# A change to a kernel

A Trainium2 kernel in Tile. Each change is traced through the code before it is run; then its result is given, and at the end why.

## The inputs

From the reference program:

~~~python
kernel_name = 'mk_decoder_preln_d4_seqx_r8_fec6e7'
~~~

The reference program's inputs, by name, type and shape:

~~~text
x: float32 [8, 256, 128]
ctx_1024: float32 [8, 512, 128]
mask_SxS2_bf1: bool [256, 512]
mask_BxS2_ik0: int32 [8, 512]
L0_attn_w_qkv: float32 [128, 3072]
L0_attn_w_out: float32 [1024, 128]
L0_attn_b_out: float32 [128]
L0_xattn_Wq: float32 [128, 128]
L0_xattn_bq: float32 [128]
L0_xattn_Wk: float32 [128, 128]
L0_xattn_bk: float32 [128]
L0_xattn_Wv: float32 [128, 128]
L0_xattn_bv: float32 [128]
L0_xattn_Wo: float32 [128, 128]
L0_xattn_bo: float32 [128]
L0_ffn_gate_w: float32 [8, 128]
L0_ffn_w13_weight: float32 [8, 512, 128]
L0_ffn_w2_weight: float32 [8, 128, 256]
L1_attn_Wq: float32 [128, 128]
L1_attn_bq: float32 [128]
L1_attn_Wk: float32 [128, 128]
L1_attn_bk: float32 [128]
L1_attn_Wv: float32 [128, 128]
L1_attn_bv: float32 [128]
L1_xattn_Wq: float32 [128, 128]
L1_xattn_bq: float32 [128]
L1_xattn_Wk: float32 [128, 128]
L1_xattn_bk: float32 [128]
L1_xattn_Wv: float32 [128, 128]
L1_xattn_bv: float32 [128]
L1_ffn_W_r: float32 [128, 128]
L1_ffn_W_k: float32 [128, 128]
L1_ffn_W_v: float32 [128, 128]
L1_ffn_mu_r: float32 [128]
L1_ffn_mu_k: float32 [128]
L2_attn_W_qkv: float32 [128, 384]
L2_attn_b_qkv: float32 [384]
L2_attn_W_proj: float32 [128, 128]
L2_attn_b_proj: float32 [128]
L2_xattn_Wq: float32 [128, 128]
L2_xattn_bq: float32 [128]
L2_xattn_Wk: float32 [128, 128]
L2_xattn_bk: float32 [128]
L2_xattn_Wv: float32 [128, 128]
L2_xattn_bv: float32 [128]
L2_xattn_Wo: float32 [128, 128]
L2_xattn_bo: float32 [128]
L2_ffn_clip_x: float32 [1]
L2_ffn_clip_down: float32 [1]
L2_ffn_w_gate: float32 [352, 128]
L2_ffn_w_up: float32 [352, 128]
L2_ffn_w_down: float32 [128, 352]
L3_attn_W_q: float32 [128, 128]
L3_attn_b_q: float32 [128]
L3_attn_W_k: float32 [128, 128]
L3_attn_b_k: float32 [128]
L3_attn_W_v: float32 [128, 128]
L3_attn_b_v: float32 [128]
L3_attn_W_o: float32 [128, 128]
L3_attn_b_o: float32 [128]
L3_xattn_Wq: float32 [128, 128]
L3_xattn_Wk: float32 [128, 128]
L3_xattn_Wv: float32 [128, 128]
L3_xattn_Wo: float32 [128, 128]
L3_xattn_Wg: float32 [128, 128]
L3_xattn_bg: float32 [128]
L3_ffn_qweights: int32 [6, 128, 128]
L3_ffn_scales: float32 [6, 128, 8]
L3_ffn_biases: float32 [6, 128]
L3_ffn_lora_a: float32 [6, 32, 128]
L3_ffn_lora_b: float32 [6, 128, 32]
L3_ffn_ln_gamma: float32 [3, 128]
L3_ffn_ln_beta: float32 [3, 128]
~~~

## The kernel

This version passes the check below. Parts that the changes do not touch are left out, as marked.

~~~python
import math
from contextlib import ExitStack
from types import SimpleNamespace
import numpy as np
import concourse.bass as bass
import concourse.tile as tile
from concourse import bass_isa, mybir
from concourse._compat import with_exitstack
from concourse.masks import make_identity
F32 = mybir.dt.float32
BF16 = mybir.dt.bfloat16
F32R = mybir.dt.float32r
I32 = mybir.dt.int32
U8 = mybir.dt.uint8
AF = mybir.ActivationFunctionType
ALU = mybir.AluOpType
AX = mybir.AxisListType
PSUM = bass.MemoryType.PSUM
P = 128
B, S, SK, D = 8, 256, 512, 128
H, DH = 16, 8
NT = B * S // P
NEG = -1.0e30
VW = DH + 1
TOP = 96
FLOOR = -1.0e20
ROUND = 12582912.0
EPS = 1e-5
ALL = (
    "L0_attn", "L0_xattn", "L0_ffn", "L1_attn", "L1_xattn", "L1_ffn",
    "L2_attn", "L2_xattn", "L2_ffn", "L3_attn", "L3_xattn", "L3_ffn",
)
OFFS = (0, 1, 2, 4, 8, 16, 32, 64, 128)
def _heads(w):
    return w.reshape(-1, 8, 2, DH).transpose(0, 2, 3, 1).reshape(-1, P)
def _col(v):
    return v.reshape(-1, 1)
def _chunks(w, n):
    out = np.zeros((n * P, w.shape[1]), np.float32)
    out[: w.shape[0]] = w
    return out.reshape(n, P, -1).transpose(1, 0, 2).reshape(P, -1)
def _rope_tables():
    ar = np.arange(0, DH, 2, dtype=np.float32)
    theta = (np.float32(1.0) / (np.power(np.float32(10000.0), ar) / np.float32(DH))).astype(np.float32)
    at = (np.arange(B, dtype=np.float32)[:, None] * theta[None, :]).astype(np.float32)
    cos, sin = np.cos(at), np.sin(at)
    one = np.concatenate([cos, cos, -sin, sin], -1).astype(np.float32)
    return np.broadcast_to(one.reshape(1, -1), (P, B * 16))
def _before(n):
    return np.broadcast_to(np.tril(np.ones((n, n), np.float32), -1).reshape(1, -1), (P, n * n))
def _fenwick():
    seen = np.arange(P)[:, None] >= np.array(OFFS)[None, :]
    return np.where(seen, 0.0, NEG).astype(np.float32)
def _weights(a):
    def mha(wq, wk, wv, wo, bq, bk):
        return {
            "wq": _heads(wq), "wk": _heads(wk), "wv": wv, "wo": wo,
            "bq": _heads(bq.reshape(1, -1)).T, "bk": _heads(bk.reshape(1, -1)).T,
        }
# ... lines 60 to 92 left out
    }
    w["L2_attn"] = {"wqkv": g("L2_attn_W_qkv"), "wo": g("L2_attn_W_proj"), "fenwick": _fenwick()}
    p = "L2_ffn_"
    w["L2_ffn"] = {
# ... lines 97 to 100 left out
    p = "L3_ffn_"
    fill = lambda m: np.concatenate([m.reshape(32, -1), np.zeros((96, m.size // 32), np.float32)], 0)
    w["L3_ffn"] = {
        "scales": g(p + "scales").transpose(1, 0, 2).reshape(P, -1),
        "bias": g(p + "biases").T,
        "la": fill(g(p + "lora_a").transpose(1, 0, 2)),
        "lb": fill(g(p + "lora_b").transpose(2, 0, 1)),
        "gamma": g(p + "ln_gamma").T, "beta": g(p + "ln_beta").T,
    }
# ... lines 110 to 114 left out
    w["L1_xattn"]["bv"] = wide(g("L1_xattn_bv"))
    w["L2_attn"]["b"], w["L2_attn"]["bo"] = wide(g("L2_attn_b_qkv")), wide(g("L2_attn_b_proj"))
    for p in ("L0_xattn", "L2_xattn"):
        w[p]["bv"], w[p]["bo"] = _col(g(p + "_bv")), wide(g(p + "_bo"))
# ... lines 119 to 139 left out
def _norm(E, b, engine=None):
    nc = E.nc
    st = E.ln.tile([P, 2, 6], F32, name="ln_st")
    mv = E.ln.tile([P, 2, 2], F32, name="ln_mv")
# ... lines 144 to 146 left out
    rstd = E.ln.tile([P, 2], F32, name="ln_rstd")
    nc.gpsimd.tensor_scalar(rstd, mv[:, :, 1], EPS, None, ALU.add)
    nc.gpsimd.tensor_tensor(rstd, rstd, E.neg_half[:, :2], ALU.pow)
    z = E.ln.tile([P, 2, D], F32, name="ln_z")
# ... lines 151 to 155 left out
def _normed(E, b, z, psum, turn_over=None):
    ps = psum.tile([P, 2, D], F32, tag="g", name="ln_ps")
    for q in range(2):
        if turn_over:
            turn_over(ps[:, q, :], z[:, q, :])
        else:
            E.nc.tensor.transpose(ps[:, q, :], z[:, q, :], E.ident)
    E.nc.scalar.copy(E.xt(b), ps.rearrange("p q t -> p (q t)"))
def _layer_norm(E, b, psum):
    _normed(E, b, _norm(E, b), psum)
def _pipeline(n, first, second, lag=1):
    for i in range(n + lag):
        if i < n:
            first(i)
        if i >= lag:
            second(i - lag)
def _l0_attn(E, ctx):
    nc, W = E.nc, E.w("L0_attn")
    wk = ctx.enter_context(E.tc.tile_pool(name="la", bufs=2))
    one = ctx.enter_context(E.tc.tile_pool(name="la1", bufs=1))
    pw = ctx.enter_context(E.tc.tile_pool(name="la_pw", bufs=2, space=PSUM))
    pg = ctx.enter_context(E.tc.tile_pool(name="la_pg", bufs=3, space=PSUM))
    scale = 64 ** -0.5
    cts = []
    for i in range(2):
        ct = one.tile([P, 8, P], F32, name=f"la_ct{i}")
        nc.gpsimd.memset(ct, 0.0)
        cts.append(ct)
    st = {}
    fills = E.heads.fills()
    def softmaxes(b):
        next(fills, lambda: None)()
        E.pre_add(b, W("bo"))
        qs = wk.tile([P, 2, 16, 64], F32, name="la_q")
        for q in range(2):
            ps = pw.tile([P, 16, 64], F32, tag="w", name="la_qps")
# ... lines 192 to 194 left out
                    flat[:, n * 512 : n * 512 + 512], E.xt(b)[:, q * P : q * P + P],
                    W("wq")[:, n * 512 : n * 512 + 512], start=True, stop=True,
                )
            mx = wk.tile([P, 16], F32, name="la_mx")
            nc.vector.tensor_reduce(mx, ps, AX.X, ALU.max)
            e = qs[:, q, :, :]
            nc.vector.tensor_tensor(e, ps, mx.unsqueeze(2).to_broadcast([P, 16, 64]), ALU.subtract)
            nc.scalar.activation(e, e, AF.Exp, scale=scale)
            sm = wk.tile([P, 16], F32, name="la_sm")
            nc.vector.tensor_reduce(sm, e, AX.X, ALU.add)
            nc.vector.reciprocal(sm, sm)
            nc.gpsimd.tensor_tensor(e, e, sm.unsqueeze(2).to_broadcast([P, 16, 64]), ALU.mult)
        ek = wk.tile([P, 8, S], F32, name="la_ek")
        sums = wk.tile([P, 8], F32, name="la_sums")
        nmx = wk.tile([P, 8], F32, name="la_nmx")
        for c2 in range(4):
            ps = pg.tile([P, 2, S], F32, tag="g", name="la_kps")
            for j in range(2):
                c = 2 * c2 + j
                nc.tensor.matmul(ps[:, j, :], W("wk")[:, c * P : c * P + P], E.xt(b), start=True, stop=True)
            nc.vector.tensor_reduce(nmx[:, 2 * c2 : 2 * c2 + 2], ps, AX.X, ALU.max, negate=True)
            for j in range(2):
                c = 2 * c2 + j
                nc.scalar.activation(
                    ek[:, c, :], ps[:, j, :], AF.Exp, bias=nmx[:, c : c + 1], accum_out=sums[:, c : c + 1]
                )
        nc.vector.reciprocal(sums, sums)
        st[b] = qs, ek, sums
    def combine(b):
        qs, ek, sums = st.pop(b)
        ks = one.tile([P, 2, 8, P], F32, name="la_k")
        for q in range(2):
            for h in range(2):
                ps = pg.tile([P, 4, P], F32, tag="g", name="la_tps")
                for c in range(4):
                    nc.tensor.transpose(ps[:, c, :], ek[:, 4 * h + c, q * P : q * P + P], E.ident)
                if h:
                    nc.scalar.copy(ks[:, q, 4 * h : 4 * h + 4, :], ps)
                else:
                    nc.vector.tensor_copy(ks[:, q, 4 * h : 4 * h + 4, :], ps)
        ct = cts[b % 2]
        qf = qs.rearrange("p q (c h) d -> p q c (h d)", h=2)
        ps = pw.tile([P, 8, P], F32, tag="w", name="la_cps")
        for c in range(8):
            for q in range(2):
                nc.tensor.matmul(ps[:, c, :], ks[:, q, c, :], qf[:, q, c, :], start=q == 0, stop=q == 1)
        for r in (slice(0, 64), slice(64, 128)):
            nc.vector.tensor_tensor(
                ct[r, :, r], ps[r, :, r], sums[r, :].unsqueeze(2).to_broadcast([64, 8, 64]), ALU.mult
            )
        ps = pw.tile([P, 8, P], F32, tag="w", name="la_gps")
        for c in range(8):
            nc.tensor.matmul(ps[:, c, :], ct[:, c, :], W("wo")[:, c * P : c * P + P], start=True, stop=True)
        gs = one.tile([P, 8, P], F32, name="la_g")
        nc.scalar.copy(gs, ps)
        ps = pg.tile([P, P], F32, tag="g", name="la_mps")
        for c in range(8):
            nc.tensor.matmul(ps, W("wvt")[:, c * P : c * P + P], gs[:, c, :], start=c == 0, stop=c == 7)
        m = wk.tile([P, P], F32, name="la_m")
        nc.vector.tensor_copy(m, ps)
        ps = pg.tile([P, 2, P], F32, tag="g", name="la_yps")
        for q in range(2):
            nc.tensor.matmul(ps[:, q, :], E.xt(b)[:, q * P : q * P + P], m, start=True, stop=True)
        E.add(b, ps)
        _layer_norm(E, b, pg)
        if b == 5:
            E.draining()
    _pipeline(B, softmaxes, combine)
class _Heads:
    def __init__(self, E, ctx):
        self.E, nc = E, E.nc
        one = ctx.enter_context(E.tc.tile_pool(name="hd", bufs=1, side="right"))
        self.g = ctx.enter_context(E.tc.tile_pool(name="hd_g", bufs=1, space=PSUM, side="right"))
        self.one = one
        self.q, self.k, self.v = [], [], []
        for i in range(2):
            self.v.append(one.tile([P, SK // P, H * VW + 32 - VW], F32, name=f"mh_v{i}"))
            self.k.append(one.tile([P, H // 2, SK], F32R, name=f"mh_k{i}"))
            self.q.append(one.tile([P, H, S], F32R, name=f"mh_q{i}"))
        self.made = 0
    def fills(self):
        fill = self.E.nc.gpsimd.memset
        for q, k, v in zip(self.q, self.k, self.v):
            yield lambda: fill(k[64:, :, :].bitcast(F32), 0.0)
            yield lambda: fill(k[TOP : TOP + 2, :, :].bitcast(F32), 1.0)
            yield lambda: (fill(q.bitcast(F32), 0.0), fill(v, 1.0))
    def third(self, ctx):
        pool = ctx.enter_context(self.E.tc.tile_pool(name="hd3", bufs=1))
        q = pool.tile([P, H, S], F32R, name="mh_q2")
        self.E.nc.gpsimd.memset(q.bitcast(F32), 0.0)
        self.q.insert(0, q)
    def begin(self, layer, keys, bias=True):
        E, nc, W = self.E, self.E.nc, self.E.w(layer)
        self.layer, self.keys, self.bias = layer, keys, bias
        self.n = keys(0).shape[1]
        self.ready = {}
        if bias:
            ps = self.g.tile([P, D], F32, tag="g", name="mh_bps")
            bvt = self.one.tile([P, D], F32, tag="bvt", name="mh_bvt")
            nc.gpsimd.tensor_copy(bvt, W("bv").to_broadcast([P, D]))
            nc.tensor.matmul(ps, bvt, W("wo"), start=True, stop=True)
            self.row = self.one.tile([P, D], F32, tag="row", name="mh_row")
            nc.vector.tensor_tensor(self.row, ps, W("bo"), ALU.add)
    def steps(self, b):
        E, nc, W, n = self.E, self.E.nc, self.E.w(self.layer), self.n
        i, at = self.made % 2, n * (self.made // 2 % (SK // n))
        q, k = self.q.pop(0), self.k[i][:, :, at : at + n]
        self.q.append(q)
        v = self.v[i][:, at // P : (at + n) // P, :]
        self.made += 1
        got = {}
        def project(what, src, m):
            ps = self.g.tile([P, m], F32, tag="g", name=f"mh_{what}ps")
            self.mm(ps, W("w" + what), src, start=True, stop=True)
            full = self.one.tile([P, m], F32, tag=f"{what}f", name=f"mh_{what}f")
            nc.scalar.activation(full, ps, AF.Identity, bias=W("b" + what))
            parts = self.one.tile([P, 2, m], F32R, tag=f"{what}p", name=f"mh_{what}p")
            nc.gpsimd.tensor_copy(parts[:, 0, :], full)
            nc.gpsimd.tensor_tensor(parts[:, 1, :], full, parts[:, 0, :], ALU.subtract)
            got[what] = parts.bitcast(F32)
        def spread_k(j):
            to = k[:64, :, :].bitcast(F32).rearrange("(a j) s n -> j a s n", j=4)
            nc.sync.dma_start(to[j], got["k"][:, (0, 1, 0, 1)[j], :])
        def spread_q(r, j):
            to = q[32 * r : 32 * r + 32, r::2, :].bitcast(F32).rearrange("(d j) s n -> j d s n", j=4)
            nc.sync.dma_start(to[j], got["q"][64 * r : 64 * r + 64, (0, 0, 1, 1)[j], :])
        def values():
            ps = self.g.tile([P, n // P, D], F32, tag="g", name="mh_vps")
            for c in range(n // P):
                self.mm(ps[:, c, :], self.keys(b)[:, c * P : c * P + P], W("wv"), start=True, stop=True)
            to = v[:, :, : H * VW].rearrange("p k (h d) -> p k h d", d=VW)
            nc.scalar.copy(to[:, :, :, :DH], ps.rearrange("p k (h d) -> p k h d", d=DH))
        def rest():
            if self.bias:
                E.pre_add(b, self.row)
            self.ready[b] = SimpleNamespace(q=q, k=k, v=v)
        two = lambda f, g: lambda: (f(), g())
        spread = [lambda j=j: spread_k(j) for j in range(4)]
        spread += [lambda r=r, j=j: spread_q(r, j) for j in range(4) for r in range(2)]
        early = [lambda: project("k", self.keys(b), n), lambda: project("q", E.xt(b), S), rest]
        return early, [two(*spread[i : i + 2]) for i in range(0, 12, 2)], values
    def mm(self, *a, **kw):
        return self.E.tc.keep_in_program_order(self.E.nc.tensor.matmul(*a, **kw))
    def turn_over(self, out, in_):
        return self.E.tc.keep_in_program_order(self.E.nc.tensor.transpose(out, in_, self.E.ident))
    def first(self):
        early, spread, values = self.steps(0)
        for f in early + spread + [values]:
            f()
def _heads_attention(E, ctx, causal=False, mask=None, key_bias=None, gate=False):
    hd, nc, W = E.heads, E.nc, E.w(E.heads.layer)
    n, ready = hd.n, hd.ready
    nk = n // P
    scale = DH ** -0.5
    masked = mask is not None or key_bias is not None
    lag = 12 if causal else 8
    slow = 2 if causal else 1
    wk = ctx.enter_context(E.tc.tile_pool(name="mh", bufs=2))
    sm = ctx.enter_context(E.tc.tile_pool(name="mhs", bufs=4))
    pe = ctx.enter_context(E.tc.tile_pool(name="mhe", bufs=4 if causal else 6))
    pg = hd.g
    ps_a = ctx.enter_context(E.tc.tile_pool(name="mh_pa", bufs=3, space=PSUM))
    ps_b = ctx.enter_context(E.tc.tile_pool(name="mh_pb", bufs=2, space=PSUM))
    mm = hd.mm
    turn_over = hd.turn_over
    todo = {}
    now = [0]
    def later(steps, f):
        todo.setdefault(now[0] + steps, []).append(f)
    units, extras = {}, {}
    def maxima(t):
        b, h = divmod(t, H)
        if h == 0 and key_bias:
            extras[b] = key_bias(b)
        if h % 4 == 0:
            u = units[t // 4] = SimpleNamespace(r=ready[b], es={}, extra=extras.get(b))
            u.nm = sm.tile([P, 3 if causal else 2, 4], F32, name="mh_nm")
        u = units[t // 4]
        q, k = u.r.q[:TOP, h, :], u.r.k[:TOP, h // 2, :]
        if causal:
            ps = ps_a.tile([P, 3, P], F32, tag="a", name="mh_sps")
            if u.extra:
                mm(ps, E.ident16, u.extra[0], start=True, stop=False, skip_group_check=True)
            else:
                mm(
                    ps[:, 0::2, :], E.ident16, E.later.unsqueeze(1).to_broadcast([P, 2, P]),
# ... lines 381 to 388 left out
        for c in range(2):
            ps = ps_a.tile([P, n], F32, tag="a", name="mh_sps")
# ... lines 391 to 394 left out
    def turn(i):
# ... lines 396 to 402 left out
        hi = sm.tile([P, 2, 4], F32R, name="mh_hi")
        nc.gpsimd.tensor_copy(hi, nm)
        u.nx = sm.tile([P, 2, 2, 4], F32, name="mh_nx")
        nc.gpsimd.tensor_copy(u.nx[:, :, 0, :], hi)
        nc.gpsimd.tensor_tensor(u.nx[:, :, 1, :], nm, hi, ALU.subtract)
    def turned(i):
        u = units[i]
        ps = pg.tile([P, 2, P], F32, tag="g", name="mh_mps")
        for c in range(2):
            turn_over(ps[:8, c, :], u.nx[:, c, :, :].rearrange("p a h -> p (a h)"))
        m = sm.tile([8, S], F32R, name="mh_m")
        nc.scalar.copy(m, ps[:8].rearrange("p c q -> p (c q)"))
        h0 = 4 * (i % 4)
        nc.scalar.dma_start(u.r.q[TOP : TOP + 2, h0 : h0 + 4, :].bitcast(F32), m.bitcast(F32))
    def exps(t):
        u, h = units[t // 4], t % H
        if causal:
            if h % 2:
                return
            ps = ps_b.tile([P, 2, 512], F32, tag="b", name="mh_bsps")
            for j in range(2):
                if u.extra:
                    mm(ps[:, j, :384], E.ident16, u.extra[1], start=True, stop=False, skip_group_check=True)
                else:
                    mm(
                        ps[:, j, :].rearrange("p (i q) -> p i q", q=P)[:, 0:3:2, :], E.later,
# ... lines 429 to 437 left out
            e = pe.tile([P, 2, 384], F32, tag="e", name="mh_e")
# ... lines 439 to 442 left out
        ps = ps_b.tile([P, nk, S], F32, tag="b", name="mh_bsps")
# ... lines 444 to 454 left out
        e = pe.tile([P, nk, S], F32, tag="e", name="mh_e")
# ... lines 456 to 459 left out
    if gate:
        gp = ctx.enter_context(E.tc.tile_pool(name="mhg", bufs=2))
    def gate_of(b):
        ps = pg.tile([P, 2, D], F32, tag="g", name="mh_gps")
        for c in range(2):
            mm(ps[:, c, :], E.xt(b)[:, c * P : c * P + P], W("wg"), start=True, stop=True)
        gates[b] = gp.tile([P, 2, D], F32, name="mh_gates")
        nc.vector.tensor_tensor(gates[b], ps, W("bg").unsqueeze(1).to_broadcast([P, 2, D]), ALU.add)
        nc.scalar.activation(gates[b], gates[b], AF.Sigmoid)
    def combine(i):
        u = units.pop(i)
        b, u4 = divmod(i, 4)
        ops = ps_a.tile([P, S], F32, tag="a", name="mh_ops")
# ... lines 473 to 480 left out
        if u4 % 2 == 0:
            osbs[b] = wk.tile([P, 2, S], F32, name="mh_osb")
# ... lines 483 to 485 left out
    def divide(b, s2):
        if s2 == 0:
            outs[b] = wk.tile([P, 2, 4, 4, DH], F32, name="mh_o")
        osb = osbs.pop(b)
        ps = pg.tile([P, 2, 2, 4, 32], F32, tag="g", name="mh_otps")
# ... lines 491 to 493 left out
        rs = wk.tile([P, 2, 2, 4], F32, name="mh_rs")
        if key_bias is not None:
            nc.vector.tensor_scalar(rs, ps[:, :, :, :, DH], 1e-30, None, ALU.max)
            nc.vector.reciprocal(rs, rs)
        else:
            nc.vector.reciprocal(rs, ps[:, :, :, :, DH])
        for q in range(2):
# ... lines 501 to 509 left out
    def finish(b):
        o = outs.pop(b).rearrange("p q s r d -> p q (s r d)")
        ps = pg.tile([P, 2, P], F32, tag="g", name="mh_ctps")
        for q in range(2):
            turn_over(ps[:, q, :], o[:, q, :])
        ot = wk.tile([P, 2, P], F32, name="mh_ot")
        nc.scalar.copy(ot, ps)
        later(slow, lambda: project_out(b, ot))
    def project_out(b, ot):
        ps = pg.tile([P, 2, D], F32, tag="g", name="mh_yps")
        for q in range(2):
            mm(ps[:, q, :], ot[:, q, :], W("wo"), start=True, stop=True)
        E.add(b, ps)
        z = _norm(E, b, nc.gpsimd)
        later(3 * slow, lambda: normed(b, z))
    def normed(b, z):
        _normed(E, b, z, pg, turn_over)
    free = lag + 4
    t, end = 0, H * B + lag + 4
    while t < end or todo:
        now[0] = t
        b, h = divmod(t, H)
        if b + 1 < B:
            if h == 0:
                early, spread, values = hd.steps(b + 1)
            if 2 <= h < 5:
                early[h - 2]()
            if 0 <= h - (5 if causal else 8) < 6:
                spread[h - (5 if causal else 8)]()
            if h == 13:
                values()
        if gate and b < B and h == 6:
            gate_of(b)
        if t < H * B:
            maxima(t)
            if t % 4 == 3:
                turn(t // 4)
        if t % 4 == 1 and 4 < t < H * B + 2:
            turned(t // 4 - 1)
        if 0 <= t - lag < H * B:
            exps(t - lag)
        c = t - lag - 4
        if c % 4 == 0 and 0 <= c < H * B:
            combine(c // 4)
        for f in todo.pop(t, ()):
# ... lines 555 to 558 left out
def _l0_xattn(E, ctx):
    nc = E.nc
    pool = ctx.enter_context(E.tc.tile_pool(name="msk", bufs=1))
    m = pool.tile([P, 2, SK], BF16, name="mask_b")
    mt = pool.tile([P, 4, S], BF16, name="mask_t")
    with E.tc.tile_pool(name="msk_raw", bufs=1) as rp, E.tc.tile_pool(name="msk_ps", bufs=2, space=PSUM) as pp:
        raw = rp.tile([P, 2, SK], U8, name="mask_raw")
        nc.sync.dma_start(raw, E.ins["mask"].rearrange("(q p) k -> p q k", p=P))
        f = rp.tile([P, 2, SK], F32, name="mask_f")
        nc.vector.tensor_scalar(f, raw, 0.0, NEG, ALU.is_equal, ALU.mult)
        nc.vector.tensor_copy(m, f)
        for q in range(2):
            ps = pp.tile([P, 4, P], F32, tag="m", name="mask_ps")
# ... lines 572 to 574 left out
    _heads_attention(E, ctx, mask=(m, mt))
def _l2_xattn(E, ctx):
    _heads_attention(E, ctx)
def _l3_attn(E, ctx):
    _heads_attention(E, ctx, causal=True)
def _l3_masks(E, ctx):
    nc = E.nc
    pool = ctx.enter_context(E.tc.tile_pool(name="km", bufs=1))
    mk = ctx.enter_context(E.tc.tile_pool(name="kmb", bufs=2))
    kb = pool.tile([P, B, 2, P], BF16, name="km")
    kt = pool.tile([P, B, 2], F32, name="km_t")
    with E.tc.tile_pool(name="km_raw", bufs=1) as rp:
        raw = rp.tile([P, B * S], I32, name="km_raw")
        nc.sync.dma_start(raw, E.ins["key_mask"].to_broadcast([P, B * S]))
        nc.gpsimd.tensor_scalar(kb.rearrange("p b i k -> p (b i k)"), raw, 0.0, NEG, ALU.is_equal, ALU.mult)
        rt = rp.tile([P, B * 2], I32, name="km_rt")
        nc.sync.dma_start(rt, E.ins["key_mask_t"])
        nc.gpsimd.tensor_scalar(kt.rearrange("p b i -> p (b i)"), rt, 0.0, NEG, ALU.is_equal, ALU.mult)
    cq = pool.tile([P, 3, P], F32, name="km_cq")
    ck = pool.tile([P, 3, P], F32, name="km_ck")
    for c, pattern, cm in ((cq, -1, 1), (ck, 1, -1)):
        nc.gpsimd.memset(c, 0.0)
        for i in (0, 2):
            nc.gpsimd.affine_select(
                out=c[:, i, :], in_=c[:, i, :], compare_op=ALU.is_ge, fill=NEG, base=0,
                pattern=[[pattern, P]], channel_multiplier=cm,
            )
    def key_bias(b):
        mq = mk.tile([P, 3, P], BF16, name="km_q")
        nc.gpsimd.tensor_tensor(mq[:, 0:2, :], cq[:, 0:2, :], kb[:, b, 0:1, :].to_broadcast([P, 2, P]), ALU.add)
        nc.gpsimd.tensor_tensor(mq[:, 2, :], cq[:, 2, :], kb[:, b, 1, :], ALU.add)
        mt = mk.tile([P, 3, P], BF16, name="km_k")
        nc.gpsimd.tensor_scalar(mt[:, 0:2, :], ck[:, 0:2, :], kt[:, b, 0:1], None, ALU.add)
        nc.gpsimd.tensor_scalar(mt[:, 2, :], ck[:, 2, :], kt[:, b, 1:2], None, ALU.add)
        return mq, mt
    return key_bias
def _l3_xattn(E, ctx):
    _heads_attention(E, ctx, causal=True, key_bias=E.key_bias, gate=True)
def _top2(E, pool, v, n, before):
# ... lines 614 to 616 left out
    eq = pool.tile(shape, F32, name=f"eq{n}")
# ... lines 618 to 620 left out
    gt = pool.tile(shape, F32, name=f"gt{n}")
    nc.vector.tensor_tensor(gt, other, own, ALU.is_gt)
    nc.vector.tensor_tensor(gt, gt, eq, ALU.add)
    rank = pool.tile([P, NT, n], F32, name=f"rank{n}")
# ... lines 625 to 627 left out
def _l0_ffn(E, ctx, pg):
    nc, W = E.nc, E.w("L0_ffn")
    wk = ctx.enter_context(E.tc.tile_pool(name="moe", bufs=2, side="right"))
    NE = 8
    comb = ctx.enter_context(E.tc.tile_pool(name="moe_c", bufs=1, side="right")).tile([P, NT, NE], F32, name="moe_comb")
    wide = lambda v: v.unsqueeze(2).to_broadcast([P, NT, NE])
    with E.tc.tile_pool(name="moe1", bufs=1, side="right") as one:
        ps = pg.tile([P, NT, NE], F32, tag="g", name="moe_rps")
# ... lines 636 to 639 left out
        sc = one.tile([P, NT, NE], F32, name="moe_sc")
        red = one.tile([P, NT], F32, name="moe_red")
# ... lines 642 to 647 left out
        groups = one.tile([P, NT, 4], F32, name="moe_groups")
# ... lines 649 to 657 left out
    def up(g, e):
        xt = E.xt2(g)
        act = wk.tile([P, 2, 512], F32, name="moe_act")
        for c in range(2):
            pgate = pg.tile([P, 512], F32, tag="g", name="moe_gps")
            pup = pg.tile([P, 512], F32, tag="g", name="moe_ups")
# ... lines 664 to 666 left out
            si = wk.tile([P, 512], F32, name="moe_si")
# ... lines 668 to 670 left out
    def down(g, e, act):
        ps = pg.tile([P, 4, D], F32, tag="g", name="moe_dps")
# ... lines 673 to 686 left out
    def unit(g):
        acts = {}
        def first(e):
            acts[e] = up(g, e)
        _pipeline(NE, first, lambda e: down(g, e, acts.pop(e)))
    return unit
def _l1_attn(E, ctx, pg):
    nc, W = E.nc, E.w("L1_attn")
    one = ctx.enter_context(E.tc.tile_pool(name="ra1", bufs=1, side="right"))
    wk = ctx.enter_context(E.tc.tile_pool(name="ra", bufs=2, side="right"))
    pp = ctx.enter_context(E.tc.tile_pool(name="rap", bufs=3, side="right"))
    scale = DH ** -0.5
    qkv = one.tile([P, 2, B, 3 * D], F32, name="ra_qkv")
    qk, v = qkv[:, :, :, : 2 * D], qkv[:, :, :, 2 * D :]
    halves = ((0, nc.vector), (1, nc.gpsimd))
    def row(i):
# ... lines 703 to 705 left out
        for q in range(2):
            ps = pg.tile([P, 3 * D], F32, tag="g", name="ra_ps")
# ... lines 708 to 710 left out
        t = wk.tile([P, 2, 32, DH], F32, name="ra_t")
# ... lines 712 to 715 left out
        full = wk.tile([P, 2, H, B], F32, name="ra_sc")
        sc = full[:, :, :, :n]
        for q, engine in halves:
            pr = pp.tile([P, B, D], F32, tag="p", name="ra_pr")
# ... lines 720 to 726 left out
        red = wk.tile([P, 2, H], F32, name="ra_red")
# ... lines 728 to 735 left out
        o = wk.tile([P, 2, D], F32, name="ra_o")
        for q, engine in halves:
            pr = pp.tile([P, H, DH, B], F32, tag="p", name="ra_pv")
# ... lines 739 to 747 left out
    def unit(g):
        row(2 * g)
        row(2 * g + 1)
    return unit
def _l1_xattn(E, ctx, pg):
    nc, W = E.nc, E.w("L1_xattn")
    wk = ctx.enter_context(E.tc.tile_pool(name="xa", bufs=2, side="right"))
    pe = ctx.enter_context(E.tc.tile_pool(name="xae", bufs=4, side="right"))
    scale = D ** -0.5
    st = {}
    def weigh(b):
        ps = pg.tile([P, S], F32, tag="g", name="xa_qps")
        nc.tensor.matmul(ps, W("wq"), E.xt(b), start=True, stop=True)
        qt = wk.tile([P, S], F32, name="xa_q")
        nc.scalar.activation(qt, ps, AF.Identity, bias=W("bq"))
        ps = pg.tile([P, SK], F32, tag="g", name="xa_kps")
        nc.tensor.matmul(ps, W("wk"), E.keys(b), start=True, stop=True)
        kt = wk.tile([P, SK], F32, name="xa_k")
        nc.scalar.activation(kt, ps, AF.Identity, bias=W("bk"))
        es = []
        for q in range(2):
            ps = pg.tile([P, SK], F32, tag="g", name="xa_sps")
            nc.tensor.matmul(ps, qt[:, q * P : q * P + P], kt, start=True, stop=True)
            nm = pe.tile([P, 1], F32, name="xa_nm")
            nc.vector.tensor_reduce(nm, ps, AX.X, ALU.max, negate=True)
            nc.vector.tensor_scalar(nm, nm, scale, None, ALU.mult)
            e = pe.tile([P, SK], F32, name="xa_e")
            sm = pe.tile([P, 1], F32, name="xa_sm")
# ... lines 776 to 778 left out
        ps = pg.tile([P, 4, D], F32, tag="g", name="xa_vps")
        for k in range(4):
            nc.tensor.matmul(ps[:, k, :], E.keys(b)[:, k * P : k * P + P], W("wv"), start=True, stop=True)
        v = wk.tile([P, 4, D], F32, name="xa_v")
        nc.vector.tensor_tensor(v, ps, W("bv").unsqueeze(1).to_broadcast([P, 4, D]), ALU.add)
        st[b] = es, v
    def apply(b):
        es, v = st.pop(b)
        for q, (e, sm) in enumerate(es):
            ps = pg.tile([P, 4, P], F32, tag="g", name="xa_tps")
            for k in range(4):
                nc.tensor.transpose(ps[:, k, :], e[:, k * P : k * P + P], E.ident)
            et = wk.tile([P, 4, P], F32, name="xa_et")
            nc.scalar.copy(et, ps)
            ps = pg.tile([P, D], F32, tag="g", name="xa_ops")
# ... lines 794 to 799 left out
def _l1_ffn(E, ctx, pg):
    nc, W = E.nc, E.w("L1_ffn")
    one = ctx.enter_context(E.tc.tile_pool(name="rk1", bufs=1, side="right"))
    wk = ctx.enter_context(E.tc.tile_pool(name="rk", bufs=2, side="right"))
    rest = one.tile([P, 2], F32, name="rk_rest")
# ... lines 805 to 807 left out
    def mix(g):
        for i, n in enumerate(("mu_r", "mu_k")):
            t = wk.tile([P, 2, S], F32, name="rk_t")
            nc.vector.tensor_scalar(t, E.xt2(g, 1), rest[:, i : i + 1], None, ALU.mult)
            m = wk.tile([P, 2, S], F32, name=f"rk_m{i}")
            nc.vector.scalar_tensor_tensor(m, E.xt2(g), W(n), t, ALU.mult, ALU.add)
            mixed[g, i] = m.rearrange("p b t -> p (b t)")
    def channels(g):
        mr, mk = mixed.pop((g, 0)), mixed.pop((g, 1))
        ps = pg.tile([P, 512], F32, tag="g", name="rk_kps")
        nc.tensor.matmul(ps, W("wk"), mk, start=True, stop=True)
        k = wk.tile([P, 512], F32, name="rk_k")
        nc.scalar.activation(k, ps, AF.Relu)
        nc.scalar.activation(k, k, AF.Square)
        ps = pg.tile([P, 4, D], F32, tag="g", name="rk_rps")
        for t in range(4):
            nc.tensor.matmul(ps[:, t, :], mr[:, t * P : t * P + P], W("wr"), start=True, stop=True)
        r = wk.tile([P, 4, D], F32, name="rk_r")
        nc.scalar.activation(r, ps, AF.Sigmoid)
        ps = pg.tile([P, 4, D], F32, tag="g", name="rk_ops")
        for t in range(4):
            nc.tensor.matmul(ps[:, t, :], k[:, t * P : t * P + P], W("wv"), start=True, stop=True)
        nc.vector.tensor_tensor(r, ps, r, ALU.mult)
        for b in range(2):
            E.add(2 * g + b, r[:, 2 * b : 2 * b + 2, :])
            _layer_norm(E, 2 * g + b, pg)
    def unit(g):
        mix(g)
        channels(g)
    return unit
def _l2_attn(E, ctx, pg):
    nc, W = E.nc, E.w("L2_attn")
    wk = ctx.enter_context(E.tc.tile_pool(name="fa", bufs=2))
    scale = DH ** -0.5
    NO = len(OFFS)
    heads = lambda a: a.rearrange("p (h d) -> p h d", d=DH)
    st = {}
    def weigh(t):
        b, half = divmod(t, 2)
        at = slice(half * P, half * P + P)
        if half == 0:
            E.pre_add(b, W("bo"))
        offs = [o for o in OFFS if o < P * (half + 1)]
        no = len(offs)
        ps = pg.tile([P, D], F32, tag="g", name="fa_qps")
        nc.tensor.matmul(ps, E.xt(b)[:, at], W("wqkv")[:, :D], start=True, stop=True)
        q = wk.tile([P, D], F32, name="fa_q")
        nc.vector.tensor_tensor(q, ps, W("b")[:, :D], ALU.add)
        qb = wk.tile([P, D], F32, tag="fa_s", name="fa_qb")
        nc.gpsimd.tensor_tensor(qb, q, W("b")[:, D : 2 * D], ALU.mult)
        pr = wk.tile([P, NO, D], F32, name="fa_pr")
        v = wk.tile([P, NO, D], F32, name="fa_v")
        for i in range(0, no, 2):
            n = min(2, no - i)
            ps = pg.tile([P, 2, 2 * D], F32, tag="g", name="fa_kvps")
            for j in range(n):
                nc.tensor.matmul(ps[:, j, :], E.xt(b, offs[i + j])[:, at], W("wqkv")[:, D:], start=True, stop=True)
            nc.vector.tensor_tensor(
                pr[:, i : i + n, :], ps[:, :n, :D], q.unsqueeze(1).to_broadcast([P, n, D]), ALU.mult
            )
            nc.scalar.copy(v[:, i : i + n, :], ps[:, :n, D:])
        sb = wk.tile([P, H], F32, name="fa_sb")
        nc.vector.tensor_reduce(sb, heads(qb), AX.X, ALU.add)
        sc = wk.tile([P, NO, H], F32, name="fa_sc")
        a = sc[:, :no, :]
        nc.vector.tensor_reduce(a, pr[:, :no, :].rearrange("p o (h d) -> p o h d", d=DH), AX.X, ALU.add)
        nc.vector.tensor_tensor(a, a, sb.unsqueeze(1).to_broadcast([P, no, H]), ALU.add)
        if half == 0:
            nc.vector.tensor_tensor(a, a, W("fenwick")[:, :no].unsqueeze(2).to_broadcast([P, no, H]), ALU.add)
        red = wk.tile([P, H], F32, name="fa_red")
        wide = red.unsqueeze(1).to_broadcast([P, no, H])
        nc.vector.tensor_reduce(red, a.rearrange("p o h -> p h o"), AX.X, ALU.max)
        nc.vector.tensor_tensor(a, a, wide, ALU.subtract)
        nc.scalar.activation(a, a, AF.Exp, scale=scale)
        nc.vector.tensor_reduce(red, a.rearrange("p o h -> p h o"), AX.X, ALU.add)
        nc.vector.reciprocal(red, red)
        nc.vector.tensor_tensor(a, a, wide, ALU.mult)
        v4 = v[:, :no, :].rearrange("p o (h d) -> p o h d", d=DH)
        nc.gpsimd.tensor_tensor(v4, v4, a.unsqueeze(3).to_broadcast([P, no, H, DH]), ALU.mult)
        st[t] = v[:, :no, :]
    def apply(t):
        o = wk.tile([P, D], F32, tag="fa_s", name="fa_o")
        nc.vector.tensor_reduce(o, st.pop(t).rearrange("p o c -> p c o"), AX.X, ALU.add)
        nc.vector.tensor_tensor(o, o, W("b")[:, 2 * D :], ALU.add)
        ps = pg.tile([P, P], F32, tag="g", name="fa_tps")
        nc.tensor.transpose(ps, o, E.ident)
        ot = wk.tile([P, P], F32, name="fa_ot")
        nc.scalar.copy(ot, ps)
        ps = pg.tile([P, D], F32, tag="g", name="fa_yps")
        nc.tensor.matmul(ps, ot, W("wo"), start=True, stop=True)
        nc.vector.tensor_tensor(E.x[:, t, :], ps, E.x[:, t, :], ALU.add)
        if t % 2:
            _layer_norm(E, t // 2, pg)
    return lambda g: _pipeline(4, lambda i: weigh(4 * g + i), lambda i: apply(4 * g + i))
def _middle(E, names):
    with ExitStack() as last, ExitStack() as scope:
        pg = last.enter_context(E.tc.tile_pool(name="mid_pg", bufs=7, space=PSUM))
        units = [MIDDLE[n](E, last if n == "L2_attn" else scope, pg) for n in names]
        for s in range(len(names) + 3):
            if s == len(names) + 2:
                scope.close()
                E.draining()
            for k in reversed(range(len(names))):
                if 0 <= s - k < 4:
                    units[k](s - k)
def _l2_ffn(E, ctx):
    nc, W = E.nc, E.w("L2_ffn")
    one = ctx.enter_context(E.tc.tile_pool(name="qf1", bufs=1))
    wk = ctx.enter_context(E.tc.tile_pool(name="qf", bufs=2))
    pg = ctx.enter_context(E.tc.tile_pool(name="qf_pg", bufs=7, space=PSUM))
    IC = ((0, P), (1, P), (2, 96))
    def quantise(to, of, inv, engine=nc.vector):
        t = wk.tile([P, 512], F32, name="qf_t")
        n, w = to.shape[0], to.shape[1]
        u = t[:n, :w]
        engine.tensor_scalar(u, of, inv, 127.0, ALU.mult, ALU.min)
        engine.tensor_scalar(u, u, -128.0, ROUND, ALU.max, ALU.add)
        engine.tensor_scalar(to, u, -ROUND, None, ALU.add)
    def inverse(name, s, n=P):
        inv = one.tile([P, s.shape[1]], F32, name=name)
        nc.vector.reciprocal(inv[:n, :], s[:n, :])
        return inv
    def transposed(to, of):
        n, w = of.shape
        ps = pg.tile([P, P], F32, tag="g", name="qf_tps")
        nc.tensor.transpose(ps[:w, :n], of, E.ident[:n, :n])
        nc.vector.tensor_copy(to, ps[:w, :n])
    wq, ws = {}, {}
    for name in ("gate", "up"):
        s = one.tile([P, 3], F32, name=f"qf_s_{name}")
        wt = one.tile([P, 3, P], BF16, name=f"qf_w_{name}")
        for c, n in IC:
            src = W(name)[:n, c * P : c * P + P]
            nc.vector.tensor_reduce(s[:n, c : c + 1], src, AX.X, ALU.max, apply_absolute_value=True)
            nc.vector.tensor_scalar(s[:n, c : c + 1], s[:n, c : c + 1], 1.0 / 127.0, None, ALU.mult)
            inv = wk.tile([P, 1], F32, name="qf_winv")
            nc.vector.reciprocal(inv[:n, :], s[:n, c : c + 1])
            i = wk.tile([P, P], F32, name="qf_int")
            quantise(i[:n, :], src, inv[:n, :])
            transposed(wt[:, c, :n], i[:n, :])
        wq[name], ws[name] = wt, s
    sd = one.tile([P, 1], F32, name="qf_s_down")
    nc.vector.tensor_reduce(sd, W("down"), AX.X, ALU.max, apply_absolute_value=True)
    nc.vector.tensor_scalar(sd, sd, 1.0 / 127.0, None, ALU.mult)
    wi = one.tile([P, 352], F32, name="qf_down_int")
    quantise(wi, W("down"), inverse("qf_inv_down", sd))
    wd = one.tile([P, 3, P], BF16, name="qf_w_down")
    for c, n in IC:
        transposed(wd[:n, c, :], wi[:, c * P : c * P + n])
    diag = one.tile([P, P], F32, name="qf_diag")
    nc.vector.tensor_scalar(diag, E.ident, sd, None, ALU.mult)
    ps = pg.tile([P, P], F32, tag="g", name="qf_srow")
    nc.tensor.matmul(ps, E.ones, diag, start=True, stop=True)
    srow = one.tile([P, D], F32, name="qf_row")
    nc.vector.tensor_copy(srow, ps)
    def scale_of(clip, parts, name):
        m = one.tile([P, 1], F32, name=name + "_m")
        nc.vector.tensor_reduce(m, parts, AX.X, ALU.max)
        s = one.tile([P, 1], F32, name=name + "_s")
        nc.gpsimd.partition_all_reduce(s, m, P, bass_isa.ReduceOp.max)
        nc.vector.tensor_scalar(s, s, clip, 1.0 / 127.0, ALU.mult, ALU.mult)
        return s
    clips = one.tile([P, 2], F32, name="qf_clips")
    for i, n in enumerate(("clip_x", "clip_down")):
        nc.scalar.activation(clips[:, i : i + 1], W(n), AF.Sigmoid)
    parts = one.tile([P, B], F32, name="qf_xm")
    for b in range(B):
        nc.vector.tensor_reduce(parts[:, b : b + 1], E.xt(b), AX.X, ALU.max, apply_absolute_value=True)
    sx = scale_of(clips[:, 0:1], parts, "qf_x")
    inv = inverse("qf_x_inv", sx)
    sg = one.tile([P, 3], F32, name="qf_sg")
    su = one.tile([P, 3], F32, name="qf_su")
    for c, n in IC:
        for to, s in ((sg, ws["gate"]), (su, ws["up"])):
            nc.vector.tensor_scalar(to[:n, c : c + 1], s[:n, c : c + 1], sx[:n, :], None, ALU.mult)
    h = one.tile([P, 3, 4, 512], F32, name="qf_h")
    hm = one.tile([P, 12], F32, name="qf_hm")
    nc.gpsimd.memset(hm, 0.0)
    for g in range(4):
        xq = wk.tile([P, 512], BF16, name="qf_xq")
        for b in range(2):
            quantise(xq[:, b * S : b * S + S], E.xt(2 * g + b), inv)
        for c, n in IC:
            pgate = pg.tile([P, 512], F32, tag="g", name="qf_gps")
            nc.tensor.matmul(pgate[:n, :], wq["gate"][:, c, :n], xq, start=True, stop=True)
            pup = pg.tile([P, 512], F32, tag="g", name="qf_ups")
            nc.tensor.matmul(pup[:n, :], wq["up"][:, c, :n], xq, start=True, stop=True)
            si = wk.tile([P, 512], F32, name="qf_si")
# ... lines 996 to 1002 left out
    for g in range(4):
        hq = wk.tile([P, 3, 512], BF16, name="qf_hq")
        for c, n in IC:
            quantise(hq[:n, c, :], h[:n, c, g, :], inv_h[:n, :])
        ps = pg.tile([P, 4, D], F32, tag="g", name="qf_dps")
# ... lines 1008 to 1012 left out
        y = wk.tile([P, 4, D], F32, name="qf_y")
# ... lines 1014 to 1019 left out
def _l3_ffn(E, ctx):
    nc, W = E.nc, E.w("L3_ffn")
    one = ctx.enter_context(E.tc.tile_pool(name="lf1", bufs=1))
    wk = ctx.enter_context(E.tc.tile_pool(name="lf", bufs=4))
    hp = ctx.enter_context(E.tc.tile_pool(name="lfh", bufs=8))
    pg = ctx.enter_context(E.tc.tile_pool(name="lf_pg", bufs=7, space=PSUM))
    weff = one.tile([P, 6, D], F32, name="lf_w")
    for i in range(6):
        w = wk.tile([P, D], F32, name="lf_dq")
# ... lines 1029 to 1032 left out
        ps = pg.tile([P, D], F32, tag="g", name="lf_wps")
        nc.tensor.matmul(ps, w, E.ident, start=True, stop=False)
# ... lines 1035 to 1041 left out
    def narrow(blk, g):
        ps = pg.tile([P, 4, D], F32, tag="g", name="lf_yps")
# ... lines 1044 to 1046 left out
        z = wk.tile([P, 4, D], F32, name="lf_z")
        row = W("brow")[:, blk * D : blk * D + D]
        nc.vector.tensor_tensor(z, ps, row.unsqueeze(1).to_broadcast([P, 4, D]), ALU.add)
        st = wk.tile([P, 4, 6], F32, name="lf_st")
        mv = wk.tile([P, 4, 2], F32, name="lf_mv")
# ... lines 1052 to 1054 left out
        rstd = wk.tile([P, 4], F32, name="lf_rstd")
# ... lines 1056 to 1062 left out
    def widen(blk, g):
        ps = pg.tile([P, 512], F32, tag="g", name="lf_zps")
        for t in range(4):
            nc.tensor.transpose(ps[:, t * P : t * P + P], zs[g][:, t, :], E.ident)
        a = wk.tile([P, 512], F32, name="lf_a")
# ... lines 1068 to 1070 left out
        ps = pg.tile([P, 512], F32, tag="g", name="lf_ops")
        nc.tensor.matmul(ps, weff[:, 2 * blk + 1, :], a, start=True, stop=True)
        new = hp.tile([P, 2, S], F32, name="lf_h")
# ... lines 1074 to 1076 left out
    def leave(g):
        ps = pg.tile([P, 4, D], F32, tag="g", name="lf_tps")
        for t in range(4):
            nc.tensor.transpose(ps[:, t, :], flat(h[g])[:, t * P : t * P + P], E.ident)
        for b in range(2):
            E.add(2 * g + b, ps[:, 2 * b : 2 * b + 2, :])
            E.store(2 * g + b)
    zs = {}
    def second(i):
        blk, g = divmod(i, 4)
        widen(blk, g)
        if blk == 2:
            leave(g)
    _pipeline(12, lambda i: narrow(*divmod(i, 4)), second, lag=2)
HEADS = {
    "L0_xattn": lambda E: E.heads.begin("L0_xattn", E.keys),
    "L2_xattn": lambda E: E.heads.begin("L2_xattn", E.keys),
    "L3_attn": lambda E: E.heads.begin("L3_attn", E.xt),
    "L3_xattn": lambda E: E.heads.begin("L3_xattn", lambda b: E.keys(b)[:, :S], bias=False),
}
LAYERS = {
    "L0_attn": _l0_attn, "L0_xattn": _l0_xattn, "L2_xattn": _l2_xattn, "L2_ffn": _l2_ffn,
    "L3_attn": _l3_attn, "L3_xattn": _l3_xattn, "L3_ffn": _l3_ffn,
}
MIDDLE = {
    "L0_ffn": _l0_ffn, "L1_attn": _l1_attn, "L1_xattn": _l1_xattn, "L1_ffn": _l1_ffn, "L2_attn": _l2_attn,
}
@with_exitstack
def kernel_body(ctx: ExitStack, tc: tile.TileContext, ins, at, out, layers=ALL):
    nc = tc.nc
    const = ctx.enter_context(tc.tile_pool(name="const", bufs=1))
    E = SimpleNamespace(nc=nc, tc=tc, ins=ins)
    E.ln = ctx.enter_context(tc.tile_pool(name="ln", bufs=3))
    E.x = const.tile([P, NT, D], F32, name="x")
    xin = ins["x"].rearrange("(t p) d -> p t d", p=P)
    for b in range(B):
        (nc.sync, nc.scalar)[b % 2].dma_start(E.x[:, 2 * b : 2 * b + 2, :], xin[:, 2 * b : 2 * b + 2, :])
    big = ctx.enter_context(tc.tile_pool(name="big", bufs=1))
    small = ctx.enter_context(tc.tile_pool(name="small", bufs=2))
    blocks = {}
    def load(layer, pool=None):
        src = ins["w_" + layer]
        n = src.shape[1]
        if pool:
            t = pool.tile([P, n], F32, name="w_" + layer)
        else:
            t = (big if n > 2048 else small).tile([P, n], F32, tag="w", name="w_" + layer)
        nc.sync.dma_start(t[:, : n // 2], src[:, : n // 2])
        nc.sync.dma_start(t[:, n // 2 :], src[:, n // 2 :])
        blocks[layer] = t
    def w(layer):
        return lambda name: blocks[layer][:, at[layer, name][0] : sum(at[layer, name])]
    E.w = w
    load(layers[0])
    ctx_t = const.tile([P, B * SK], F32, name="ctx_t")
    for b in range(0, B, 2):
        nc.scalar.dma_start(ctx_t[:, b * SK : (b + 2) * SK], ins["ctx_t"][:, b * SK : (b + 2) * SK])
    E.keys = lambda b: ctx_t[:, b * SK : (b + 1) * SK]
    E.ident = const.tile([P, P], F32, name="ident")
    make_identity(nc, E.ident)
    E.ident16 = const.tile([P, P], BF16, name="ident16")
    nc.vector.tensor_copy(E.ident16, E.ident)
    E.ones = const.tile([P, P], F32, name="ones")
    nc.gpsimd.memset(E.ones, 1.0)
    E.neg_half = const.tile([P, 4], F32, name="neg_half")
    nc.gpsimd.memset(E.neg_half, -0.5)
    tri = const.tile([P, P], F32, name="tri")
    nc.gpsimd.memset(tri, 0.0)
    nc.gpsimd.affine_select(
        out=tri, in_=tri, compare_op=ALU.is_ge, fill=NEG, base=0, pattern=[[-1, P]], channel_multiplier=1
    )
    E.later = const.tile([P, P], BF16, name="later")
    nc.gpsimd.tensor_copy(E.later, tri)
    xts = []
    for g in range(4):
        t = const.tile([P, 2, P + S], F32, name=f"xt{g}")
        nc.gpsimd.memset(t[:, :, :P], 0.0)
        xts.append(t)
    E.xt = lambda b, back=0: xts[b // 2][:, b % 2, P - back : P - back + S]
    E.xt2 = lambda g, back=0: xts[g][:, :, P - back : P - back + S]
    def add(b, y):
        v = E.x[:, 2 * b : 2 * b + 2, :]
        nc.vector.tensor_tensor(v, y, v, ALU.add)
    def pre_add(b, row):
        v = E.x[:, 2 * b : 2 * b + 2, :]
        nc.gpsimd.tensor_tensor(v, v, row.unsqueeze(1).to_broadcast([P, 2, D]), ALU.add)
    oview = out.rearrange("(t p) d -> p t d", p=P)
    def store(b):
        nc.sync.dma_start(oview[:, 2 * b : 2 * b + 2, :], E.x[:, 2 * b : 2 * b + 2, :])
    E.add, E.pre_add, E.store = add, pre_add, store
    with tc.tile_pool(name="first_ps", bufs=4, space=PSUM) as first:
        for b in range(B):
            _layer_norm(E, b, first)
    hd = ctx.enter_context(ExitStack())
    begun = set()
    def heads(fill=True):
        E.heads = _Heads(E, hd)
        if fill:
            for f in E.heads.fills():
                f()
    def begin(layer):
        if layer in HEADS and layer not in begun:
            begun.add(layer)
            if not E.heads:
                heads()
            HEADS[layer](E)
            E.heads.first()
    E.heads = None
    if layers[0] == "L0_attn":
        heads(fill=False)
    late = ctx.enter_context(ExitStack())
    parts, i = [], 0
    while i < len(layers):
        n = 1
        while layers[i] in MIDDLE and i + n < len(layers) and layers[i + n] in MIDDLE:
            n += 1
        parts.append(layers[i : i + n])
        i += n
    for i, part in enumerate(parts):
        layer, following = part[0], parts[i + 1][0] if i + 1 < len(parts) else None
        E.draining = lambda: begin(following)
        if layer in MIDDLE:
            hd.close()
            E.heads = None
            with tc.tile_pool(name="mid_w", bufs=1) as pool:
                for n in part[1:]:
                    load(n, pool)
                if following:
                    load(following)
                _middle(E, part)
            continue
        if following:
            load(following)
        begin(layer)
        if layer == "L3_attn" or (layer == "L3_xattn" and i == 0):
            E.heads.third(late)
            E.key_bias = _l3_masks(E, late)
        with ExitStack() as scope:
            LAYERS[layer](E, scope)
        if layer == "L3_xattn":
            late.close()
    if layers[-1] != "L3_ffn":
        for b in range(B):
            store(b)
def kernel(**inputs):
    import concourse.bacc as bacc
    from concourse.bass_utils import run_bass_kernel_spmd
    arrays, at = _pack(inputs)
    nc = bacc.Bacc("TRN2", target_bir_lowering=False, num_devices=1)
    ins = {
        name: nc.dram_tensor("in_" + name, a.shape, mybir.dt.from_np(a.dtype), kind="ExternalInput").ap()
        for name, a in arrays.items()
    }
    out = nc.dram_tensor("out_x", (B * S, D), F32, kind="ExternalOutput").ap()
    with tile.TileContext(nc) as tc:
        kernel_body(tc, ins, at, out)
    r = run_bass_kernel_spmd(nc, [{"in_" + n: a for n, a in arrays.items()}], core_ids=[0])
    return np.asarray(r.results[0]["out_x"]).reshape(B, S, D)
~~~

## The check

Each version is built for the chip and then run in the instruction-level simulator with its race detector on. The run must end, and the outputs must be finite and agree with the reference within bounds. A version can fail by a data race, a semaphore race, a deadlock, NaN or inf, wrong values, a read of memory that it has not written, or a refusal by the build. The simulator fills memory that was never written with NaN and refuses most reads of bytes that still belong to an earlier tile. Tile gives a tile its slot at its first write; tiles of one tag take their slots in the order in which the code first writes them, while other ready work may be reordered; a deadlock over slots is found when the kernel is built.

## Change 1, to the kernel above

~~~diff
--- before.py
+++ after.py
@@ -275,9 +275,9 @@
     def fills(self):
         fill = self.E.nc.gpsimd.memset
         for q, k, v in zip(self.q, self.k, self.v):
-            yield lambda: fill(k[64:, :, :].bitcast(F32), 0.0)
-            yield lambda: fill(k[TOP : TOP + 2, :, :].bitcast(F32), 1.0)
-            yield lambda: (fill(q.bitcast(F32), 0.0), fill(v, 1.0))
+            yield lambda k=k: fill(k[64:, :, :].bitcast(F32), 0.0)
+            yield lambda k=k: fill(k[TOP : TOP + 2, :, :].bitcast(F32), 1.0)
+            yield lambda q=q, v=v: (fill(q.bitcast(F32), 0.0), fill(v, 1.0))
     def third(self, ctx):
         pool = ctx.enter_context(self.E.tc.tile_pool(name="hd3", bufs=1))
         q = pool.tile([P, H, S], F32R, name="mh_q2")
@@ -904,7 +904,7 @@
         pg = last.enter_context(E.tc.tile_pool(name="mid_pg", bufs=7, space=PSUM))
         units = [MIDDLE[n](E, last if n == "L2_attn" else scope, pg) for n in names]
         for s in range(len(names) + 3):
-            if s == len(names) + 2:
+            if s == len(names) + 2 and names[-1] == "L2_attn":
                 scope.close()
                 E.draining()
             for k in reversed(range(len(names))):
@@ -1171,16 +1171,19 @@
     begun = set()
     def heads(fill=True):
         E.heads = _Heads(E, hd)
-        if fill:
-            for f in E.heads.fills():
-                f()
+        E.unfilled = list(E.heads.fills()) if fill else []
     def begin(layer):
         if layer in HEADS and layer not in begun:
             begun.add(layer)
             if not E.heads:
                 heads()
+            fills, E.unfilled = E.unfilled, []
+            for f in fills[:3]:
+                f()
             HEADS[layer](E)
             E.heads.first()
+            for f in fills[3:]:
+                f()
     E.heads = None
     if layers[0] == "L0_attn":
         heads(fill=False)
~~~

### Trace

1. The diff, hunk by hunk.
 - `fills`: each lambda gets default arguments (`k=k`, `q=q, v=v`). It touches `mh_k0/1`, `mh_q0/1`, `mh_v0/1`.
 - `_middle`: `E.draining()` and `scope.close()` at `s == len(names) + 2` gain the condition `names[-1] == "L2_attn"`.
 - `heads`: fills no longer run on creation; they are stored in `E.unfilled`, a new name.
 - `begin`: runs `fills[:3]`, then `HEADS[layer](E)` and `E.heads.first()`, then `fills[3:]`. No shape, tag, pool or PSUM tile changes.

2. Binding of the lambdas. The old generator yielded a closure over the loop variables, which was right only when each was called before the next iteration. Now `list(E.heads.fills())` exhausts the generator first. With late binding all six entries would address `k[1]`, `q[1]`, `v[1]`, leaving set 0 unfilled. The defaults prevent this: entries 0 and 1 hold `mh_k0`, entry 2 holds `mh_q0` and `mh_v0`, entries 3 and 4 hold `mh_k1`, entry 5 holds `mh_q1` and `mh_v1`. Callers pass no arguments (`f()` and `next(fills, lambda: None)()`), so the defaults stand. `fill` and `F32` are the same objects on every iteration.

3. First use: the L0 route. `layers[0] == "L0_attn"`, so `heads(fill=False)` sets `E.unfilled = []`. Six fills come from `next(fills, ...)()` at the head of `softmaxes(b)`, for b = 0 to 5. `_pipeline` with lag 1 runs `softmaxes(6)` and then `combine(5)` at i = 6, and `combine(5)` calls `E.draining()`. All six fills are therefore traced before `begin("L0_xattn")`. Is the lazy `zip` upset by `self.q.pop(0)` in `steps`? At `softmaxes(6)` the iterator reaches index 2 of a two-entry list and stops; the first pop comes later, inside `first()`. At `softmaxes(7)` the generator is already finished. In `begin`, `fills` is the empty list, both slices are empty, and the order of instructions is the former one.

4. Is `E.unfilled` always defined when `begin` reads it? `begin` reads it only past `if not E.heads: heads()`. Either `heads()` just wrote it, or E.heads is an object made by an earlier `heads` call, which wrote it too. The `SimpleNamespace` attribute therefore exists on every path. The line `fills, E.unfilled = E.unfilled, []` evaluates the right side first, so `fills` receives the old list.

5. The parts. ALL splits into L0_attn, L0_xattn, the middle group (L0_ffn, L1_attn, L1_xattn, L1_ffn, L2_attn), L2_xattn, L2_ffn, L3_attn, L3_xattn, L3_ffn. The only middle group has five names ending in `"L2_attn"`, so the new condition is true at s = 7, exactly where the old one fired. At s = 7 the loop over k leaves only k = 4 with unit 3 of L2_attn. L2_attn's pool `fa` is on `last`, so it outlives `scope.close()`. The second hunk changes nothing for this run.

6. Second creation. Before `_middle`, `hd.close()` and `E.heads = None`. At s = 7, `begin("L2_xattn")` calls `heads()`, which makes the pools and six tiles and lists six fills. No steps have run yet, so `zip` pairs `q[0],k[0],v[0]` and then `q[1],k[1],v[1]`. The three first fills write: `k0[64:]` to 0, `k0[96:98]` to 1, and all of `q0` to 0 with `v0` to 1. The 1.0 fill still follows the 0.0 fill over the same rows, and both are gpsimd writes that Tile orders as overlapping writes.

7. What does `first()` touch? `steps(0)`: `made` = 0, so i = 0, n = 512, `at = 512 * (0 // 2 % 1)` = 0. It takes `self.q.pop(0)` = `mh_q0`, `k[0][:, :, 0:512]` and `v[0][:, 0:4, :]`. `spread_k` writes `k[:64]`, `spread_q` writes rows 0 to 63 of `q`, and `values` writes the first 8 of every 9 columns of `v`. All are set 0, already filled by `fills[:3]`. Would a set-0 fill land after the spread and erase it? None does: entries 3 to 5 name set 1 only, by step 2.

8. Set 1: first reader or partial writer. `steps(1)` has i = 1, takes the popped `mh_q1`, `k[1]` and `v[1]`; it is called in `_heads_attention` at t = 0 with b + 1 = 1, and its parts run from h = 2 on. That is the L2_xattn part, after `_middle` has returned, hence after `fills[3:]` in program order. The overlapping later DMA writes and the score reads of rows to TOP = 96, plus rows 96 and 97 where read, are ordered by Tile after the memsets. A middle trip, `steps(2)`: i = 0, q list is [q0, q1] again, so set 0 is reused with its zeros, ones and `v` ones still in place. The last, `steps(7)`: i = 1, `q1`.

9. Does the delayed first write upset slots? `mh_k1`, `mh_q1`, `mh_v1` have names of their own in pool `hd` with bufs=1; no other tile shares a tag with them, so moving their first write past `mh_bvt`, `mh_row`, `kf`, `kp`, `qf`, `qp` reverses no order within a tag. What those bytes may wait for is the right-side pools released before, whose accessors are all traced earlier. Nothing in `first()` needs set 1, so no wait points from `first()` to these memsets and back. The set of tiles is unchanged, so no space grows.

10. Engine legality and neighbours. The memsets stay on gpsimd into SBUF with the same operands, starts 64 and 96, as before. Among their new gpsimd neighbours are `rest`'s `pre_add`, which writes `E.x`, and the part-splitting copies, which write `kp` and `qp`; none of these shares bytes with set 1. The Trainium skill's GPSIMD page warns that consecutive Pool instructions are no barrier between the cores; here each memset fills its own core's partitions, and later consumers are ordered by Tile's semaphores. PSUM is untouched: `hd_g` keeps its single bank beside `mid_pg`'s seven.

11. Later layers. The object made for L2_xattn serves L3_attn and L3_xattn; `E.unfilled` is `[]` by then, so `begin("L3_attn")` runs no fill and cannot erase live data. `third` zeroes its own `mh_q2` and inserts it after `begin`, unchanged. For L3_attn `made` starts at 8: i = 0, n = 256, at = 0, on filled buffers. The draining call of `_l2_ffn` and the one in the attention tail are in lines left out, but they reach only `begin`, whose behaviour with an empty list is that of the earlier code.

12. Weighing. Nothing found fails. The riskiest new access is the use of set 1, whose fills now come after `first()`; it closes by `for f in fills[3:]: f()` preceding any `steps(1)` and by the defaults that bind each entry to its own set. The forecast is a pass, with small doubt for the slot timing inside the builder.

Verdict before the run: it passes the check (chance of passing: 95 in 100).

### Result

The version passed the check.

## Why change 1 passed

A near version read memory that it had not written, or went out of bounds:

~~~text
RuntimeError: Attempt to read data for sbuf tensor mh_q0_8386 (id: 1106) accessed memory that's potentially conflicting with
  - xa_et_8024 (line 791, id: 1040)
~~~

From that version to this one:

~~~diff
--- before.py
+++ after.py
@@ -276,7 +276,7 @@
         fill = self.E.nc.gpsimd.memset
         for q, k, v in zip(self.q, self.k, self.v):
-            yield lambda: fill(k[64:, :, :].bitcast(F32), 0.0)
-            yield lambda: fill(k[TOP : TOP + 2, :, :].bitcast(F32), 1.0)
-            yield lambda: (fill(q.bitcast(F32), 0.0), fill(v, 1.0))
+            yield lambda k=k: fill(k[64:, :, :].bitcast(F32), 0.0)
+            yield lambda k=k: fill(k[TOP : TOP + 2, :, :].bitcast(F32), 1.0)
+            yield lambda q=q, v=v: (fill(q.bitcast(F32), 0.0), fill(v, 1.0))
     def third(self, ctx):
         pool = ctx.enter_context(self.E.tc.tile_pool(name="hd3", bufs=1))
@@ -905,5 +905,5 @@
         units = [MIDDLE[n](E, last if n == "L2_attn" else scope, pg) for n in names]
         for s in range(len(names) + 3):
-            if s == len(names) + 2:
+            if s == len(names) + 2 and names[-1] == "L2_attn":
                 scope.close()
                 E.draining()
~~~

The risky place is `E.unfilled = list(E.heads.fills())`. It runs the generator to its end before any fill is called. A lambda that reads the loop's `q, k, v` when called would then see the last pair only, so all six fills would go to `mh_k1`, `mh_q1` and `mh_v1`. The defaults `k=k` and `q=q, v=v` fix each lambda to its own set. That is Python's rule for closures, taken from the code.

The near version differs in the lambdas and in a condition that is true for `ALL`, since its middle group ends in `"L2_attn"`. So in it `mh_q0` got no fill. `spread_q` writes rows 0 to 63 only, and of each 32-row half every second head, while `maxima` takes `u.r.q[:TOP, h, :]`, rows 0 to 95. The unfilled bytes still belonged to `xa_et`, a tile of an earlier right-side pool, and the message names exactly `mh_q0` and `xa_et`. The reading instruction is likely the score matmul, whose line is left out.

Before the change, `for f in E.heads.fills(): f()` called each lambda before the generator moved on, and `softmaxes` still does so through `next(fills, ...)()`. The second half, `fills[3:]`, is traced before `steps(1)` takes set 1.

The trace in hindsight. The forecast was right. Step 2 decided it, with steps 6 to 8 placing each fill before its use.

Step 10 is false in "here each memset fills its own core's partitions". Counted from the operand's start, `k[64:, :, :]` gives partitions 96 to 111 to core 2, while `k[TOP : TOP + 2, :, :]` starts at 96 and gives 96 and 97 to core 0. Two cores write the same bytes, so a wait between the fills is needed on the chip. The pair stands in the earlier kernel too; whether the built program has that wait is not printed (chip: not run).

Step 11 leaned on left-out lines for further draining calls. The result settles the doubt on slot timing in the build.

To carry over. When a change collects a generator of lambdas into a list before calling them, check that each lambda binds the loop's tiles at creation; otherwise every fill goes to the last set and the first set is read unfilled.
